# Embedding gather, three compressed interaction layers and a top MLP

A Trainium2 kernel in raw Bass, and a series of changes to it. Each change is traced through the code, then its result is given.

The batch is cut into `NP` = 16 pairs of 1024 columns. Pool gathers embedding rows into two `gath` buffers, 16 gathers to a pair, and `sp` stores each pair to `x0_dram` and reloads it in replicated layouts into `x_rep`, `x_rot` and the three-deep `m_rep`. Layer 0 forms field products partly from elementwise products and partly from squares of sums; layers 1 and 2 multiply tiles of `m_rep` by the previous state replicated in `rep[0]` and `rep[1]`, on the vector engine and Pool, and the tensor engine contracts the products with weights laid out by `by_tile`. The scalar engine applies the activations and replicates states, and the sums over `D` end in `z_sb` and feed the top MLP. Explicit semaphores order all queues.

## The inputs

The reference program's inputs, by name, type and shape:

~~~text
dense_ctx: float32 [1024, 16]
ids: int32 [1024, 32]
tbl_0: float32 [1000, 16]
tbl_1: float32 [12500, 16]
tbl_2: float32 [125000, 16]
tbl_3: float32 [12500, 16]
tbl_4: float32 [125000, 16]
tbl_5: float32 [1250, 16]
tbl_6: float32 [1000, 16]
tbl_7: float32 [1000, 16]
tbl_8: float32 [1250, 16]
tbl_9: float32 [125000, 16]
tbl_10: float32 [1000, 16]
tbl_11: float32 [12500, 16]
tbl_12: float32 [125000, 16]
tbl_13: float32 [125000, 16]
tbl_14: float32 [1000, 16]
tbl_15: float32 [1250, 16]
tbl_16: float32 [125000, 16]
tbl_17: float32 [12500, 16]
tbl_18: float32 [125000, 16]
tbl_19: float32 [12500, 16]
tbl_20: float32 [1000, 16]
tbl_21: float32 [12500, 16]
tbl_22: float32 [125000, 16]
tbl_23: float32 [125000, 16]
tbl_24: float32 [125000, 16]
tbl_25: float32 [1000, 16]
tbl_26: float32 [125000, 16]
tbl_27: float32 [1000, 16]
tbl_28: float32 [1250, 16]
tbl_29: float32 [1000, 16]
tbl_30: float32 [125000, 16]
tbl_31: float32 [12500, 16]
W_top1: float32 [208, 512]
b_top1: float32 [512]
W_top2: float32 [512, 256]
b_top2: float32 [256]
W_top3: float32 [256, 1]
L0_rec_W0: float32 [32, 32, 64]
L0_rec_W1: float32 [32, 64, 64]
L0_rec_W2: float32 [32, 64, 64]
~~~

## The kernel

This version passes the check below.

~~~python
from contextlib import ExitStack
import concourse.bass as bass
from concourse import mybir
F32 = mybir.dt.float32
I32 = mybir.dt.int32
U32 = mybir.dt.uint32
ALU = mybir.AluOpType
RELU = mybir.ActivationFunctionType.Relu
SQUARE = mybir.ActivationFunctionType.Square
AX_X = mybir.AxisListType.X
B, M, D = 1024, 32, 16
K = 64
Q = 4
CHUNK = 512
PAIR = 2 * CHUNK
NP = B * D // PAIR
BP = PAIR // D
BC = CHUNK // D
GPP = BP // Q
T = M // Q
ST = 4
XT = 2
QB = 2
RING = 4
POOL_RING = 2
M_BUFS = 3
POOL_FROM = 3
HG = GPP // 2
F1, F2 = 512, 256
NCTX = 16
SLOTS = [(1, 0)]
for _p in range(1, NP):
    SLOTS += [(1, _p), (2, _p - 1)]
SLOTS += [(2, NP - 1)]
NS = len(SLOTS)
SLOT_OF = {s: i for i, s in enumerate(SLOTS)}
def v0_units(i):
    return 3 if i >= POOL_FROM else 4
UNIT_BASE = [0]
for _i in range(NS):
    UNIT_BASE.append(UNIT_BASE[-1] + v0_units(_i) + 4)
SUMS_AT = [(3, 5), (4, 6)] + [(0, 3)] * NS
POOL_SEQ = [("x", 2)]
for _i in range(POOL_FROM, NS):
    POOL_SEQ.append(("u", _i))
    if SLOTS[_i][0] == 1 and SLOTS[_i][1] + 1 < NP:
        POOL_SEQ.append(("x", SLOTS[_i][1] + 1))
POOL_AT = {s: i for i, s in enumerate(POOL_SEQ)}
def build(nc, ids, limits, tables, wa, wb, wd, sel, selt, w1, w2, wt1, bt1, wt2, bt2, wt3, dense, out):
    ctx = ExitStack()
    with ctx:
        def sb(name, shape, dt=F32):
            return ctx.enter_context(nc.sbuf_tensor(name, shape, dt))
        def pb(name, shape):
            return ctx.enter_context(nc.psum_tensor(name, shape, F32))
        def sem(name):
            return ctx.enter_context(nc.semaphore(name))
        x0_dram = nc.dram_tensor("x0_scratch", [NP, 2 * M, PAIR], F32).ap()
        ids_sb = sb("ids_sb", [128, NP * GPP], I32)
        lim_sb = sb("lim_sb", [128, 2])
        rows_sb = sb("rows_sb", [128, NP * GPP], U32)
        gath = [sb(f"gath{i}", [128, GPP, D]) for i in range(2)]
        x0c = [sb(f"x0c{i}", [2 * M, CHUNK]) for i in range(2)]
        x_rep = sb("x_rep", [128, PAIR])
        x_rot = sb("x_rot", [128, XT, PAIR])
        xsq = sb("xsq", [2 * M, CHUNK])
        sums_sq = sb("sums_sq", [128, QB, PAIR])
        m_rep = sb("m_rep", [128, M_BUFS * T, PAIR])
        wa_sb = sb("wa_sb", [128, ST, K])
        wb_sb = sb("wb_sb", [128, ST, K])
        w0_sb = sb("w0_sb", [128, ST, K])
        wd_sb = sb("wd_sb", [2 * M, K])
        wdiag_sb = sb("wdiag_sb", [2 * M, K])
        sel_sb = sb("sel_sb", [2 * M, QB, 128])
        selt_sb = sb("selt_sb", [128, QB, 2 * M])
        w_sb = [None, sb("w1_sb", [128, 2, T, K]), sb("w2_sb", [128, 2, T, K])]
        b1_sb = sb("b1_sb", [128, F1 // 128])
        b2_sb = sb("b2_sb", [128, F2 // 128])
        wt3_sb = sb("wt3_sb", [128, F2 // 128])
        state = [sb(f"state{l}", [128, CHUNK]) for l in range(3)]
        z_sb = [sb(f"z{l}_sb", [128, NP, BC]) for l in range(3)]
        xb = [sb(f"xb{i}", [128, PAIR]) for i in range(2)]
        prod = sb("prod", [128, RING, 2, PAIR])
        prod_pool = sb("prod_pool", [128, POOL_RING, 2, PAIR])
        spare = (NP - 3) % M_BUFS * T
        z01 = m_rep[:, spare, :]
        z2c = m_rep[0:K + NCTX, spare + 1, :]
        wt2_sb = m_rep[:, spare + 2, :].rearrange("p (c f) -> p c f", f=F2)
        wt1a = m_rep[:, spare + 3, 0:F1]
        wt1b = m_rep[0:K + NCTX, spare + 3, F1:2 * F1]
        h1 = prod[:, 0:2, :, :].rearrange("p a b c -> p (a b) c")
        h2 = prod[:, 2, :, :]
        y_sb = prod[0:1, 3, 0, :]
        rep = [pb(f"rep{v}", [128, PAIR]) for v in range(2)]
        acc1 = pb("acc1", [128, CHUNK])
        acc2 = pb("acc2", [128, CHUNK])
        pair_sum = pb("pair_sum", [128, PAIR])
        acc0 = pair_sum[:, 0:CHUNK]
        acc_of = [acc0, acc1, acc2]
        top = [rep[0][:, 0:CHUNK], rep[0][:, CHUNK:PAIR], rep[1][:, 0:CHUNK], rep[1][:, CHUNK:PAIR]]
        ids_in = sem("ids_in")
        w0_in = sem("w0_in")
        w1_in = sem("w1_in")
        w2_in = sem("w2_in")
        top_in = sem("top_in")
        rows_ready = sem("rows_ready")
        w0_summed = sem("w0_summed")
        w0_ready = sem("w0_ready")
        diag_summed = sem("diag_summed")
        diag_ready = sem("diag_ready")
        gathered = [[sem(f"gathered{i}_{h}") for h in range(2)] for i in range(2)]
        x0_stored = sem("x0_stored")
        x0c_in = [sem(f"x0c_in{i}") for i in range(2)]
        x_in = sem("x_in")
        m_in = [[sem(f"m_in{i}_{j}") for j in range(T // 2)] for i in range(M_BUFS)]
        sums_ready = sem("sums_ready")
        sq_ready = sem("sq_ready")
        sq_used = sem("sq_used")
        xsq_ready = sem("xsq_ready")
        first_x = sem("first_x")
        first_rep = sem("first_rep")
        l0_done = sem("l0_done")
        rep0_ready = sem("rep0_ready")
        rep1_ready = sem("rep1_ready")
        xb_ready = sem("xb_ready")
        unit_ready = sem("unit_ready")
        unit_used = sem("unit_used")
        pool_ready = sem("pool_ready")
        pool_used = sem("pool_used")
        state_ready = [sem(f"state_ready{l}") for l in range(3)]
        z_ready = [sem(f"z_ready{l}") for l in range(3)]
        z_in = [sem(f"z_in{i}") for i in range(2)]
        top_ready = sem("top_ready")
        top_read = sem("top_read")
        y_ready = sem("y_ready")
        out_done = sem("out_done")
        def after(eng, s, count):
            if count > 0:
                eng.wait_ge(s, count)
        def m_tiles(p, t, n):
            first = p % M_BUFS * T + t
            return m_rep[:, first:first + n, :]
        def half_landed(eng, p, h):
            eng.wait_ge(gathered[p % 2][h], 16 * HG * (p // 2 + 1))
        def m_loaded(eng, p, j):
            eng.wait_ge(m_in[p % M_BUFS][j], 16 * Q * (p // M_BUFS + 1))
        def x_multiplied(eng, p):
            if p < 2:
                eng.wait_ge(first_x, p + 1)
            else:
                eng.wait_ge(pool_ready, POOL_AT[("x", p)] + 1)
        def slot_read(eng, i):
            eng.wait_ge(unit_ready, UNIT_BASE[i + 1])
            if i >= POOL_FROM:
                eng.wait_ge(pool_ready, POOL_AT[("u", i)] + 1)
        block = ctx.enter_context(nc.Block())
        @block.sync
        def _(sp):
            sp.dma_start(ids_sb[:, :], ids).then_inc(ids_in, 16)
            sp.dma_start(lim_sb[:, :], limits).then_inc(ids_in, 16)
            for p in range(NP):
                for h in range(2):
                    half_landed(sp, p, h)
                dst = x0_dram[p].rearrange("(again m) c -> again (m c)", again=2).rearrange("again (r c) -> r again c", c=PAIR // Q)
                src = gath[p % 2][:, :, :].rearrange("r g d -> r (g d)")
                sp.dma_start(dst, src[:, None, :].to_broadcast([128, 2, PAIR // Q])).then_inc(x0_stored, 16)
                sp.wait_ge(x0_stored, 16 * (p + 1))
                after(sp, l0_done, p - 1)
                for a in range(2):
                    sp.dma_start(x0c[p % 2][M * a:M * a + M, :],
                                 x0_dram[p, 0:M, CHUNK * a:CHUNK * a + CHUNK]).then_inc(x0c_in[p % 2], 16)
                if p > 0:
                    x_multiplied(sp, p - 1)
                rows = x0_dram[p, 0:1, :]
                src = bass.AP(rows.tensor, rows.offset, [[PAIR, M], [0, Q], [1, PAIR]])
                sp.dma_start(x_rep[:, :], src).then_inc(x_in, 16)
                for t in range(XT):
                    rows = x0_dram[p, 1 + Q * t:2 + Q * t, :]
                    src = bass.AP(rows.tensor, rows.offset, [[PAIR, M], [PAIR, Q], [1, PAIR]])
                    sp.dma_start(x_rot[:, t, :], src).then_inc(x_in, 16)
                if p >= M_BUFS:
                    slot_read(sp, SLOT_OF[(2, p - M_BUFS)])
                for j in range(T // 2):
                    for q in range(Q):
                        m = Q * 2 * j + q
                        rows = x0_dram[p, m:m + 1, :]
                        src = bass.AP(rows.tensor, rows.offset, [[0, M], [Q * PAIR, 2], [1, PAIR]])
                        dst = m_tiles(p, 2 * j, 2)[M * q:M * q + M]
                        sp.dma_start(dst, src).then_inc(m_in[p % M_BUFS][j], 16)
            slot_read(sp, SLOT_OF[(2, NP - 3)])
            for src, dst in ((wt1[0:2 * K, :], wt1a), (wt1[2 * K:3 * K + NCTX, :], wt1b), (wt2, wt2_sb), (wt3, wt3_sb[:, :]),
                             (bt1, b1_sb[:, :]), (bt2, b2_sb[:, :]), (dense, z2c[K:K + NCTX, :])):
                sp.dma_start(dst, src).then_inc(top_in, 16)
            for half in range(2):
                ps = slice(NP // 2 * half, NP // 2 * half + NP // 2)
                for l, dst in ((0, z01[0:K, :]), (1, z01[K:2 * K, :]), (2, z2c[0:K, :])):
                    sp.wait_ge(z_ready[l], ps.stop)
                    v = dst.rearrange("k (p a b) -> k p a b", a=2, b=BC)
                    for a in range(2):
                        sp.dma_start(v[:, ps, a, :], z_sb[l][K * a:K * a + K, ps, :]).then_inc(z_in[half], 16)
            sp.wait_ge(y_ready, Q)
            sp.dma_start(out.rearrange("b one -> one b"), y_sb).then_inc(out_done, 16)
            sp.wait_ge(out_done, 16)
        @block.gpsimd
        def _(pool):
            def gather(first, count):
                for n in range(first, min(first + count, NP * GPP)):
                    p, g = n // GPP, n % GPP
                    if g == 0:
                        after(pool, x0_stored, 16 * (p - 1))
                    if g == 0 or g == HG:
                        h = n // HG - 2
                        if h >= 0:
                            half_landed(pool, h // 2, h % 2)
                    pool.indirect_dma_start(
                        out=gath[p % 2][:, g, :], out_offset=None, in_=tables,
                        in_offset=bass.IndirectOffsetOnAxis(ap=rows_sb[:, n:n + 1], axis=0),
                    ).then_inc(gathered[p % 2][g // HG], 16)
            def product(at, in0, in1):
                if at < POOL_RING:
                    pool.wait_ge(l0_done, at + 1)
                else:
                    pool.wait_ge(pool_used, at - POOL_RING + 1)
                nc.gpsimd.tensor_tensor(prod_pool[:, at % POOL_RING], in0, in1[:, None, :].to_broadcast([128, 2, PAIR]),
                                        ALU.mult).then_inc(pool_ready, 1)
            def layer0_product(p):
                pool.wait_ge(x_in, 16 * (1 + XT) * (p + 1))
                product(POOL_AT[("x", p)], x_rot[:, :, :], x_rep)
            def unit(i):
                l, p = SLOTS[i]
                m_loaded(pool, p, T // 2 - 1)
                pool.wait_ge(xb_ready, i - POOL_FROM + 1)
                product(POOL_AT[("u", i)], m_tiles(p, T - 2, 2), xb[i % 2])
            pool.wait_ge(rows_ready, 1)
            gather(0, 56)
            layer0_product(2)
            gather(56, 16)
            ahead = 72
            for i in range(POOL_FROM, NS):
                l, p = SLOTS[i]
                if l == 1:
                    unit(i)
                    gather(ahead, 4)
                    if p + 1 < NP:
                        layer0_product(p + 1)
                    gather(ahead + 4, 2)
                    ahead += 6
                else:
                    gather(ahead, 5)
                    unit(i)
                    gather(ahead + 5, 5)
                    ahead += 10
        @block.vector
        def _(dve):
            dve.wait_ge(ids_in, 32)
            nc.vector.tensor_scalar(rows_sb[:, :], ids_sb[:, :], lim_sb[:, 0:1], lim_sb[:, 1:2],
                                    ALU.min, ALU.add).then_inc(rows_ready, 1)
            dve.wait_ge(w0_in, 5 * 16)
            nc.vector.tensor_tensor(w0_sb[:, 0:XT, :], wa_sb[:, 0:XT, :], wb_sb[:, 0:XT, :], ALU.add)
            nc.vector.tensor_tensor(wa_sb[:, XT:ST, :], wa_sb[:, XT:ST, :], wb_sb[:, XT:ST, :], ALU.add).then_inc(w0_summed, 1)
            dve.wait_ge(w0_summed, 1)
            nc.vector.tensor_scalar(w0_sb[:, XT:ST, :], wa_sb[:, XT:ST, :], 0.5, None, ALU.mult).then_inc(w0_ready, 1)
            dve.wait_ge(diag_summed, 1)
            nc.vector.tensor_tensor(wdiag_sb[:, :], wd_sb[:, :], acc1[0:2 * M, 0:K], ALU.subtract).then_inc(diag_ready, 1)
            def first_layer0(p):
                dve.wait_ge(x_in, 16 * (1 + XT) * (p + 1))
                nc.vector.tensor_tensor(prod_pool[:, p], x_rot[:, :, :], x_rep[:, None, :].to_broadcast([128, XT, PAIR]),
                                        ALU.mult).then_inc(first_x, 1)
            def unit(number, in0, in1):
                after(dve, unit_used, number - RING + 1)
                nc.vector.tensor_tensor(prod[:, number % RING], in0, in1[:, None, :].to_broadcast([128, 2, PAIR]),
                                        ALU.mult).then_inc(unit_ready, 1)
            def sum_d(l, p):
                dve.wait_ge(state_ready[l], p + 1)
                nc.vector.tensor_reduce(out=z_sb[l][:, p, :], in_=state[l][:, :].rearrange("k (b d) -> k b d", d=D),
                                        op=ALU.add, axis=AX_X).then_inc(z_ready[l], 1)
            first_layer0(0)
            dve.wait_ge(state_ready[0], 1)
            for v in range(2):
                for q in range(Q):
                    last = nc.vector.tensor_copy(rep[v][M * q:M * q + M, CHUNK:PAIR], state[0][K + M * v:K + M * v + M, :])
                last.then_inc(first_rep, 1)
            for i, (l, p) in enumerate(SLOTS):
                base, nv = UNIT_BASE[i], v0_units(i)
                if i >= POOL_FROM:
                    dve.wait_ge(xb_ready, i - POOL_FROM + 1)
                else:
                    dve.wait_ge(rep0_ready, i + 1)
                if i == 0:
                    dve.wait_ge(first_rep, 1)
                for u in range(nv):
                    m_loaded(dve, p, u)
                    unit(base + u, m_tiles(p, 2 * u, 2), rep[0])
                    if u == 1 and l == 1 and p < 2:
                        sum_d(0, p)
                    if u == 1 and l == 1 and p > 0:
                        sum_d(1, p - 1)
                dve.wait_ge(rep1_ready, i + 1)
                if i == 0:
                    dve.wait_ge(first_rep, 2)
                for u in range(T // 2):
                    m_loaded(dve, p, u)
                    unit(base + nv + u, m_tiles(p, 2 * u, 2), rep[1])
                    if i == 0 and u == 0:
                        first_layer0(1)
                    if u == 0 and l == 2 and p + 2 < NP:
                        sum_d(0, p + 2)
                    if u == 1 and l == 2 and p > 0:
                        sum_d(2, p - 1)
                    if u == 1 and i == NS - 1:
                        sum_d(1, NP - 1)
            sum_d(2, NP - 1)
            dve.wait_ge(top_ready, 2 * (F1 + F2) // 128 + 1)
            for j in range(2, Q):
                nc.vector.tensor_copy(y_sb[:, B // Q * j:B // Q * j + B // Q],
                                      top[0][M * j:M * j + 1, 0:B // Q]).then_inc(y_ready, 1)
        @block.scalar
        def _(act):
            for src, dst, signal in ((wa, wa_sb[:, :, :], w0_in), (wb, wb_sb[:, :, :], w0_in), (wd, wd_sb[:, :], w0_in),
                                     (selt, selt_sb[:, :, :], w0_in), (sel, sel_sb[:, :, :], w0_in),
                                     (w1, w_sb[1][:, :, :, :], w1_in), (w2, w_sb[2][:, :, :, :], w2_in)):
                act.dma_start(dst, src).then_inc(signal, 16)
            def relu_state(l, p):
                after(act, z_ready[l], p)
                if l < 2 and p > 0:
                    act.wait_ge(rep1_ready, SLOT_OF[(l + 1, p - 1)] + 1)
                nc.scalar.activation(state[l][:, :], acc_of[l][:, :], RELU).then_inc(state_ready[l], 1)
            def relu_slot(i):
                act.wait_ge(unit_used, UNIT_BASE[i + 1])
                if i >= POOL_FROM:
                    act.wait_ge(pool_used, POOL_AT[("u", i)] + 1)
                relu_state(*SLOTS[i])
            def relu0(p):
                act.wait_ge(l0_done, p + 1)
                relu_state(0, p)
            def square_x(p):
                act.wait_ge(x0c_in[p % 2], 32 * (p // 2 + 1))
                after(act, l0_done, p)
                nc.scalar.activation(xsq[:, :], x0c[p % 2][:, :], SQUARE).then_inc(xsq_ready, 1)
            def square(p, t):
                act.wait_ge(sums_ready, QB * p + t + 1)
                after(act, sq_used, p)
                nc.scalar.activation(sums_sq[:, t, :], pair_sum[:, :], SQUARE).then_inc(sq_ready, 1)
            def replicate(i, v, chunks=2):
                l, p = SLOTS[i]
                act.wait_ge(state_ready[l - 1], p + 1)
                for a in range(chunks):
                    for q in range(Q):
                        last = nc.scalar.copy(rep[v][M * q:M * q + M, CHUNK * a:CHUNK * a + CHUNK],
                                              state[l - 1][K * a + M * v:K * a + M * v + M, :])
                last.then_inc(rep1_ready if v else rep0_ready, 1)
            def copy_xb(i):
                if i < POOL_FROM:
                    return
                act.wait_ge(rep0_ready, i + 1)
                if i - 2 >= POOL_FROM:
                    act.wait_ge(pool_ready, POOL_AT[("u", i - 2)] + 1)
                nc.scalar.copy(xb[i % 2][:, :], rep[0][:, :]).then_inc(xb_ready, 1)
            square_x(0)
            square(0, 0)
            square(0, 1)
            relu0(0)
            replicate(0, 0, 1)
            replicate(0, 1, 1)
            for i, (l, p) in enumerate(SLOTS):
                nxt = p + 1 if l == 1 and p + 1 < NP else None
                if i > 0:
                    act.wait_ge(unit_ready, UNIT_BASE[i])
                    replicate(i, 1)
                if i == 0:
                    square_x(1)
                    square(1, 0)
                    square(1, 1)
                    relu0(1)
                elif i > 1 and nxt is not None:
                    square_x(nxt)
                    square(nxt, 0)
                if l == 2 and p + 2 < NP:
                    relu0(p + 2)
                at_once = 0 < i < NS - 1 and SLOTS[i + 1] == (2, SLOTS[i - 1][1])
                if at_once:
                    relu_slot(i - 1)
                if i + 1 < NS:
                    act.wait_ge(unit_ready, UNIT_BASE[i] + v0_units(i))
                    replicate(i + 1, 0)
                    copy_xb(i + 1)
                if i == 1:
                    square_x(nxt)
                    square(nxt, 0)
                    square(nxt, 1)
                elif i > 1 and nxt is not None:
                    square(nxt, 1)
                if i > 0 and not at_once:
                    relu_slot(i - 1)
            relu_slot(NS - 1)
            act.wait_ge(top_in, 7 * 16)
            g = 0
            for half in range(2):
                for mt in range(F1 // 128):
                    act.wait_ge(top_ready, g + 1)
                    nc.scalar.activation(h1[:, mt, CHUNK * half:CHUNK * half + CHUNK], top[g % 4], RELU,
                                         bias=b1_sb[:, mt:mt + 1]).then_inc(top_read, 1)
                    g += 1
            for half in range(2):
                for mt in range(F2 // 128):
                    act.wait_ge(top_ready, g + 1)
                    nc.scalar.activation(h2[:, mt, CHUNK * half:CHUNK * half + CHUNK], top[g % 4], RELU,
                                         bias=b2_sb[:, mt:mt + 1]).then_inc(top_read, 1)
                    g += 1
            act.wait_ge(top_ready, g + 1)
            for j in range(2):
                nc.scalar.copy(y_sb[:, B // Q * j:B // Q * j + B // Q],
                               top[0][M * j:M * j + 1, 0:B // Q]).then_inc(y_ready, 1)
        @block.tensor
        def _(pe):
            def pair_sums(p, t):
                n = QB * p + t
                pe.wait_ge(x0c_in[p % 2], 32 * (p // 2 + 1))
                if t == 0:
                    after(pe, state_ready[0], p)
                else:
                    pe.wait_ge(sq_ready, n)
                for a in range(2):
                    last = nc.tensor.matmul(pair_sum[:, CHUNK * a:CHUNK * a + CHUNK], sel_sb[M * a:M * a + M, t, :],
                                            x0c[p % 2][M * a:M * a + M, :], start=True, stop=True)
                last.then_inc(sums_ready, 1)
            def layer0(p):
                pe.wait_ge(sq_ready, QB * p + QB)
                for t in range(QB):
                    for a in range(2):
                        last = nc.tensor.matmul(acc0[K * a:K * a + K, :], w0_sb[:, XT + t, :],
                                                sums_sq[:, t, CHUNK * a:CHUNK * a + CHUNK], start=t == 0, stop=False)
                last.then_inc(sq_used, 1)
                x_multiplied(pe, p)
                at = p if p < 2 else POOL_AT[("x", p)] % POOL_RING
                for t in range(XT):
                    for a in range(2):
                        last = nc.tensor.matmul(acc0[K * a:K * a + K, :], w0_sb[:, t, :],
                                                prod_pool[:, at, t, CHUNK * a:CHUNK * a + CHUNK], start=False, stop=False)
                if p >= 2:
                    last.then_inc(pool_used, 1)
                pe.wait_ge(xsq_ready, p + 1)
                for a in range(2):
                    last = nc.tensor.matmul(acc0[K * a:K * a + K, :], wdiag_sb[M * a:M * a + M, :],
                                            xsq[M * a:M * a + M, :], start=False, stop=True)
                last.then_inc(l0_done, 1)
            def unit(acc, src, ws, start, stop, used):
                for k, w in enumerate(ws):
                    for a in range(2):
                        last = nc.tensor.matmul(acc[K * a:K * a + K, :], w, src[:, k, CHUNK * a:CHUNK * a + CHUNK],
                                                start=start and k == 0, stop=stop and k == 1)
                last.then_inc(used, 1)
            pe.wait_ge(w0_ready, 1)
            for t in range(QB):
                last = nc.tensor.matmul(acc1[0:2 * M, 0:K], selt_sb[:, t, :], w0_sb[:, XT + t, :], start=t == 0, stop=t == QB - 1)
            last.then_inc(diag_summed, 1)
            pair_sums(0, 0)
            pair_sums(0, 1)
            pe.wait_ge(diag_ready, 1)
            layer0(0)
            pe.wait_ge(w1_in, 16)
            pe.wait_ge(w2_in, 16)
            for i, (l, p) in enumerate(SLOTS):
                base, nv = UNIT_BASE[i], v0_units(i)
                acc, w = acc_of[l], w_sb[l]
                pooled = i >= POOL_FROM
                after(pe, state_ready[l], p)
                for n in range(nv + 4):
                    pe.wait_ge(unit_ready, base + n + 1)
                    v, u = (0, n) if n < nv else (1, n - nv)
                    unit(acc, prod[:, (base + n) % RING], [w[:, v, 2 * u + k, :] for k in range(2)],
                         n == 0, not pooled and n == nv + 3, unit_used)
                    if l == 1 and p + 1 < NP and n in SUMS_AT[i]:
                        pair_sums(p + 1, SUMS_AT[i].index(n))
                    if i == 0 and n == 6:
                        layer0(1)
                if pooled:
                    at = POOL_AT[("u", i)]
                    pe.wait_ge(pool_ready, at + 1)
                    unit(acc, prod_pool[:, at % POOL_RING], [w[:, 0, T - 2 + k, :] for k in range(2)], False, True, pool_used)
                if i > 0 and l == 1 and p + 1 < NP:
                    layer0(p + 1)
            pe.wait_ge(top_in, 7 * 16)
            g = 0
            for half in range(2):
                pe.wait_ge(z_in[half], 6 * 16)
                cols = slice(CHUNK * half, CHUNK * half + CHUNK)
                for mt in range(F1 // 128):
                    f = slice(128 * mt, 128 * mt + 128)
                    after(pe, top_read, g - 3)
                    nc.tensor.matmul(top[g % 4], wt1a[:, f], z01[:, cols], start=True, stop=False)
                    nc.tensor.matmul(top[g % 4], wt1b[:, f], z2c[:, cols], start=False, stop=True).then_inc(top_ready, 1)
                    g += 1
            for half in range(2):
                cols = slice(CHUNK * half, CHUNK * half + CHUNK)
                for mt in range(F2 // 128):
                    pe.wait_ge(top_read, max(g - 3, (half + 1) * (F1 // 128)))
                    for kt in range(F1 // 128):
                        last = nc.tensor.matmul(top[g % 4], wt2_sb[:, kt, 128 * mt:128 * mt + 128], h1[:, kt, cols],
                                                start=kt == 0, stop=kt == F1 // 128 - 1)
                    last.then_inc(top_ready, 1)
                    g += 1
            pe.wait_ge(top_read, g)
            for kt in range(F2 // 128):
                for j in range(Q):
                    last = nc.tensor.matmul(top[0][M * j:M * j + 1, 0:B // Q], wt3_sb[:, kt:kt + 1],
                                            h2[:, kt, B // Q * j:B // Q * j + B // Q],
                                            start=kt == 0, stop=kt == F2 // 128 - 1)
            last.then_inc(top_ready, 1)
def kernel(**inputs):
    import numpy as np
    import concourse.bacc as bacc
    from concourse.bass_utils import run_bass_kernel_spmd
    nc = bacc.Bacc("TRN2", target_bir_lowering=False, num_devices=1)
    tbls = [np.asarray(inputs[f"tbl_{f}"]) for f in range(M)]
    sizes = np.array([t.shape[0] for t in tbls])
    firsts = np.concatenate([[0], np.cumsum(sizes)[:-1]])
    w0 = np.asarray(inputs["L0_rec_W0"])
    k = np.arange(1, M // 2 + 1).reshape(ST, 1, Q) + np.zeros((1, M, 1), int)
    m = np.arange(M).reshape(1, M, 1) + np.zeros((ST, 1, Q), int)
    pm, ph = m.ravel(), (m + k).ravel() % M
    twice = (k.ravel() < M // 2).astype(np.float32)[:, None]
    def by_pair(a):
        return a.reshape(ST, 128, K).transpose(1, 0, 2)
    sel = np.zeros((M, ST * 128), np.float32)
    sel[pm, np.arange(ST * 128)] = 1
    sel[ph, np.arange(ST * 128)] = 1
    sel = sel.reshape(M, ST, 128)[:, XT:]
    def by_tile(w):
        return np.asarray(w).reshape(T, Q, 2, M, K).transpose(1, 3, 2, 0, 4).reshape(128, 2, T, K)
    def by_column(v, n):
        return np.asarray(v).reshape(n, 128).T
    ids = np.asarray(inputs["ids"]).reshape(NP, Q, GPP, M).transpose(3, 1, 0, 2).reshape(128, -1)
    args = {
        "ids": ids,
        "limits": np.repeat(np.stack([sizes - 1, firsts], 1).astype(np.float32), Q, axis=0),
        "tables": np.concatenate(tbls, axis=0),
        "wa": by_pair(w0[pm, ph]),
        "wb": by_pair(np.where(twice, w0[ph, pm], np.zeros_like(w0[ph, pm]))),
        "wd": np.tile(w0[np.arange(M), np.arange(M)], (2, 1)),
        "sel": np.tile(sel, (2, 1, 1)),
        "selt": np.tile(sel.transpose(2, 1, 0), (1, 1, 2)),
        "w1": by_tile(inputs["L0_rec_W1"]),
        "w2": by_tile(inputs["L0_rec_W2"]),
        "wt1": np.asarray(inputs["W_top1"]),
        "bt1": by_column(inputs["b_top1"], F1 // 128),
        "wt2": np.asarray(inputs["W_top2"]).reshape(F1 // 128, 128, F2).transpose(1, 0, 2),
        "bt2": by_column(inputs["b_top2"], F2 // 128),
        "wt3": by_column(inputs["W_top3"], F2 // 128),
        "dense": np.asarray(inputs["dense_ctx"]).T,
    }
    arrays, aps = {}, []
    for name, a in args.items():
        a = np.ascontiguousarray(a)
        arrays[f"in_{name}"] = a
        aps.append(nc.dram_tensor(f"in_{name}", a.shape, mybir.dt.from_np(a.dtype), kind="ExternalInput").ap())
    aps.append(nc.dram_tensor("out_y", (B, 1), F32, kind="ExternalOutput").ap())
    build(nc, *aps)
    r = run_bass_kernel_spmd(nc, [arrays], core_ids=[0])
    return r.results[0]["out_y"]
~~~

## The check

Each version is built for the chip and then run in the instruction-level simulator with its race detector on. The run must end, and the outputs must be finite and agree with the reference within bounds. A version can fail by a data race (a PSUM bank conflict among them), a semaphore race, a deadlock, NaN or inf, wrong values, a read of memory that it has not written, or a refusal by the build. The simulator fills memory that was never written with NaN and refuses most reads of bytes that still belong to an earlier tile.

## Change 1, to the kernel above

~~~diff
--- before.py
+++ after.py
@@ -25,7 +25,7 @@
 POOL_RING = 2
 M_BUFS = 3
 POOL_FROM = 3
-HG = GPP // 2
+IN_FLIGHT = 12
 F1, F2 = 512, 256
 NCTX = 16
 SLOTS = [(1, 0)]
@@ -108,7 +108,7 @@
         w0_ready = sem("w0_ready")
         diag_summed = sem("diag_summed")
         diag_ready = sem("diag_ready")
-        gathered = [[sem(f"gathered{i}_{h}") for h in range(2)] for i in range(2)]
+        gathered = [sem(f"gathered{i}") for i in range(2)]
         x0_stored = sem("x0_stored")
         x0c_in = [sem(f"x0c_in{i}") for i in range(2)]
         x_in = sem("x_in")
@@ -140,8 +140,6 @@
         def m_tiles(p, t, n):
             first = p % M_BUFS * T + t
             return m_rep[:, first:first + n, :]
-        def half_landed(eng, p, h):
-            eng.wait_ge(gathered[p % 2][h], 16 * HG * (p // 2 + 1))
         def m_loaded(eng, p, j):
             eng.wait_ge(m_in[p % M_BUFS][j], 16 * Q * (p // M_BUFS + 1))
         def x_multiplied(eng, p):
@@ -159,8 +157,7 @@
             sp.dma_start(ids_sb[:, :], ids).then_inc(ids_in, 16)
             sp.dma_start(lim_sb[:, :], limits).then_inc(ids_in, 16)
             for p in range(NP):
-                for h in range(2):
-                    half_landed(sp, p, h)
+                sp.wait_ge(gathered[p % 2], 16 * GPP * (p // 2 + 1))
                 dst = x0_dram[p].rearrange("(again m) c -> again (m c)", again=2).rearrange("again (r c) -> r again c", c=PAIR // Q)
                 src = gath[p % 2][:, :, :].rearrange("r g d -> r (g d)")
                 sp.dma_start(dst, src[:, None, :].to_broadcast([128, 2, PAIR // Q])).then_inc(x0_stored, 16)
@@ -208,14 +205,13 @@
                     p, g = n // GPP, n % GPP
                     if g == 0:
                         after(pool, x0_stored, 16 * (p - 1))
-                    if g == 0 or g == HG:
-                        h = n // HG - 2
-                        if h >= 0:
-                            half_landed(pool, h // 2, h % 2)
+                    if n >= IN_FLIGHT:
+                        landed = n - IN_FLIGHT
+                        pool.wait_ge(gathered[landed // GPP % 2], 16 * (landed // GPP // 2 * GPP + landed % GPP + 1))
                     pool.indirect_dma_start(
                         out=gath[p % 2][:, g, :], out_offset=None, in_=tables,
                         in_offset=bass.IndirectOffsetOnAxis(ap=rows_sb[:, n:n + 1], axis=0),
-                    ).then_inc(gathered[p % 2][g // HG], 16)
+                    ).then_inc(gathered[p % 2], 16)
             def product(at, in0, in1):
                 if at < POOL_RING:
                     pool.wait_ge(l0_done, at + 1)
~~~

The change gives each `gath` buffer one `gathered` semaphore in place of two, and makes each gather from gather 12 (counted from 0) on wait for the gather `IN_FLIGHT` places earlier. Two things are to be checked: whether the count that `gather` waits for can be reached only once gather `landed` is complete, and whether `16 * GPP * (p // 2 + 1)` covers exactly the gathers that the store of `gath` reads.

With `n = 12`, `landed` is 0, so Pool waits for `gathered[0]` to reach `16 * (0 + 0 + 1)`, which is 16. By then it has issued gathers 0 to 11 with no wait on any of them. All twelve belong to pair 0, and each adds 16 to that one semaphore. The page "DMA: Bandwidth & Descriptors" of the Trainium skill says that the 16 comes from engines that finish independently, and that transfers in flight on one semaphore can fill each other's count. Early engine increments of gathers 1 to 11 can help to supply the 16 while gather 0 is incomplete.

For the store, 16 gathers of 16 make 256 per pair. Gathers of pair `p + 2` wait for `x0_stored` at `16 * (p + 1)`, behind the store of `p`. The store's count therefore covers exactly its own and earlier gathers.

The wait in `gather` protects no bytes, since gather 12 writes its own column, so a chip's data would not be harmed. The check still refuses a wait that different gathers can satisfy: a semaphore race on `gathered[0]`.

Verdict: it fails with a semaphore race.

Result: the version failed with a semaphore race.

~~~text
SemaphoreRace: Pool (I-563) waits for semaphore $110 gathered0 >= 16, which can be met by Pool (I-527) (incremented it to 16) and also by Pool (I-560) (incremented it to 192): on hardware the wait may pass after either.
~~~

## Change 2, to the kernel above

~~~diff
--- before.py
+++ after.py
@@ -25,7 +25,7 @@
 POOL_RING = 2
 M_BUFS = 3
 POOL_FROM = 3
-HG = GPP // 2
+IN_FLIGHT = 12
 F1, F2 = 512, 256
 NCTX = 16
 SLOTS = [(1, 0)]
@@ -108,7 +108,7 @@
         w0_ready = sem("w0_ready")
         diag_summed = sem("diag_summed")
         diag_ready = sem("diag_ready")
-        gathered = [[sem(f"gathered{i}_{h}") for h in range(2)] for i in range(2)]
+        gathered = [sem(f"gathered{i}") for i in range(2)]
         x0_stored = sem("x0_stored")
         x0c_in = [sem(f"x0c_in{i}") for i in range(2)]
         x_in = sem("x_in")
@@ -140,8 +140,6 @@
         def m_tiles(p, t, n):
             first = p % M_BUFS * T + t
             return m_rep[:, first:first + n, :]
-        def half_landed(eng, p, h):
-            eng.wait_ge(gathered[p % 2][h], 16 * HG * (p // 2 + 1))
         def m_loaded(eng, p, j):
             eng.wait_ge(m_in[p % M_BUFS][j], 16 * Q * (p // M_BUFS + 1))
         def x_multiplied(eng, p):
@@ -159,8 +157,7 @@
             sp.dma_start(ids_sb[:, :], ids).then_inc(ids_in, 16)
             sp.dma_start(lim_sb[:, :], limits).then_inc(ids_in, 16)
             for p in range(NP):
-                for h in range(2):
-                    half_landed(sp, p, h)
+                sp.wait_ge(gathered[p % 2], 16 * GPP * (p // 2 + 1))
                 dst = x0_dram[p].rearrange("(again m) c -> again (m c)", again=2).rearrange("again (r c) -> r again c", c=PAIR // Q)
                 src = gath[p % 2][:, :, :].rearrange("r g d -> r (g d)")
                 sp.dma_start(dst, src[:, None, :].to_broadcast([128, 2, PAIR // Q])).then_inc(x0_stored, 16)
@@ -208,14 +205,10 @@
                     p, g = n // GPP, n % GPP
                     if g == 0:
                         after(pool, x0_stored, 16 * (p - 1))
-                    if g == 0 or g == HG:
-                        h = n // HG - 2
-                        if h >= 0:
-                            half_landed(pool, h // 2, h % 2)
                     pool.indirect_dma_start(
                         out=gath[p % 2][:, g, :], out_offset=None, in_=tables,
                         in_offset=bass.IndirectOffsetOnAxis(ap=rows_sb[:, n:n + 1], axis=0),
-                    ).then_inc(gathered[p % 2][g // HG], 16)
+                    ).then_inc(gathered[p % 2], 16)
             def product(at, in0, in1):
                 if at < POOL_RING:
                     pool.wait_ge(l0_done, at + 1)
~~~

The change gives each `gath` buffer one `gathered` semaphore in place of two, and removes the waits on landed gathers from `gather`. Two things are to be checked: whether the `x0_stored` wait alone bounds the gathers outstanding on the Pool queue and protects `gath` from early overwriting, and whether `gathered[p % 2]` reaches `16 * GPP * (p // 2 + 1)` only when all gathers of `p` have landed.

For the first gather of pair `p`, Pool runs `after(pool, x0_stored, 16 * (p - 1))`, so the store of pair `p - 2` is complete. That store followed the wait for all gathers of `p - 2`. Its reads of `gath[p % 2]` are over before new writes begin, and only pairs `p - 1` and `p`, 32 gathers, can be outstanding. `sp` waits after every store, so `x0_stored` never has two stores in flight.

A gather of 128 rows takes 128 data and 16 completion descriptors per side, 16 bytes each; 32 gathers need 73,728 bytes. The Trainium skill, in "DMA: Bandwidth & Descriptors" and the SBUF sizes, gives each ring 16 partitions of 16 KiB, or 262,144 bytes. The queue is bounded.

Each pair adds `16 * GPP` = 256 to its semaphore. When `sp` waits for `16 * GPP * (p // 2 + 1)`, the gathers issued on that semaphore sum to at most that number, because pair `p + 2` stays behind the store that follows this wait. Every one of them must have landed.

Verdict: it passes the check.

Result: the version passed the check.

## Change 3, on top of change 2

~~~diff
--- before.py
+++ after.py
@@ -25,7 +25,6 @@
 POOL_RING = 2
 M_BUFS = 3
 POOL_FROM = 3
-IN_FLIGHT = 12
 F1, F2 = 512, 256
 NCTX = 16
 SLOTS = [(1, 0)]
@@ -179,9 +178,9 @@
                     slot_read(sp, SLOT_OF[(2, p - M_BUFS)])
                 for j in range(T // 2):
                     for q in range(Q):
-                        m = Q * 2 * j + q
+                        m = T * q + 2 * j
                         rows = x0_dram[p, m:m + 1, :]
-                        src = bass.AP(rows.tensor, rows.offset, [[0, M], [Q * PAIR, 2], [1, PAIR]])
+                        src = bass.AP(rows.tensor, rows.offset, [[0, M], [1, 2 * PAIR]])
                         dst = m_tiles(p, 2 * j, 2)[M * q:M * q + M]
                         sp.dma_start(dst, src).then_inc(m_in[p % M_BUFS][j], 16)
             slot_read(sp, SLOT_OF[(2, NP - 3)])
~~~

The change loads two adjacent rows of `x0_dram` into each `m_rep` tile pair, starting at `T * q + 2 * j`, and removes an unused constant. Two things are to be checked: whether the source pattern `[[0, M], [1, 2 * PAIR]]` fills the two tiles of `m_tiles(p, 2 * j, 2)` in order, and whether each row in `m_rep` meets its own weights as `by_tile` lays them out.

In `x0_dram[p]` rows are `PAIR` = 1024 elements apart, so 2048 contiguous elements from row `m` are rows `m` and `m + 1`. The destination `m_tiles(p, 2 * j, 2)` is two adjacent tiles, contiguous in each partition. Row `T * q + 2 * j` fills tile `2 * j` and the next row fills tile `2 * j + 1`; the highest row is 24 + 7 = 31. The loads are in order and in range, and block `q`, tile `t` of `m_rep` now holds row `8 * q + t`.

`by_tile` still reshapes the first axis as `(T, Q)`, so block `q`, tile `t` of `w_sb` holds the weights of row `4 * t + q`. The two indices agree only where `7 * q = 3 * t`, which is `(0, 0)` and `(3, 7)`: two of 32 rows.

At block 1, tile 0 the product uses row 8 of the embeddings, and the matmul contracts it with the weights of row 1. Both `w1` and `w2` go through `by_tile`, so layers 1 and 2 sum wrong terms for 30 of 32 rows and the output has wrong values.

Verdict: it gives wrong values.

Result: the version gave wrong values.

~~~text
output 0 (1024, 1): relative error 5.077e-01 (under 2e-2 is asked for); farthest at (554, 0): -1.1327381134033203 for 32.341590881347656
~~~

## Change 4, on top of change 2

~~~diff
--- before.py
+++ after.py
@@ -25,7 +25,7 @@
 POOL_RING = 2
 M_BUFS = 3
 POOL_FROM = 3
-IN_FLIGHT = 12
+HG = GPP // 2
 F1, F2 = 512, 256
 NCTX = 16
 SLOTS = [(1, 0)]
@@ -179,9 +179,9 @@
                     slot_read(sp, SLOT_OF[(2, p - M_BUFS)])
                 for j in range(T // 2):
                     for q in range(Q):
-                        m = Q * 2 * j + q
+                        m = T * q + 2 * j
                         rows = x0_dram[p, m:m + 1, :]
-                        src = bass.AP(rows.tensor, rows.offset, [[0, M], [Q * PAIR, 2], [1, PAIR]])
+                        src = bass.AP(rows.tensor, rows.offset, [[0, M], [1, 2 * PAIR]])
                         dst = m_tiles(p, 2 * j, 2)[M * q:M * q + M]
                         sp.dma_start(dst, src).then_inc(m_in[p % M_BUFS][j], 16)
             slot_read(sp, SLOT_OF[(2, NP - 3)])
@@ -520,7 +520,7 @@
     sel[ph, np.arange(ST * 128)] = 1
     sel = sel.reshape(M, ST, 128)[:, XT:]
     def by_tile(w):
-        return np.asarray(w).reshape(T, Q, 2, M, K).transpose(1, 3, 2, 0, 4).reshape(128, 2, T, K)
+        return np.asarray(w).reshape(Q, T, 2, M, K).transpose(0, 3, 2, 1, 4).reshape(128, 2, T, K)
     def by_column(v, n):
         return np.asarray(v).reshape(n, 128).T
     ids = np.asarray(inputs["ids"]).reshape(NP, Q, GPP, M).transpose(3, 1, 0, 2).reshape(128, -1)
~~~

The change loads adjacent rows of `x0_dram` into each `m_rep` tile pair, reorders the weights in `by_tile`, and replaces one unused constant with another. Two things are to be checked: whether partition block `q` and tile `t` stand for the same row in `m_rep` and in `by_tile`, and whether the source of `2 * PAIR` contiguous elements is a valid match for the destination `m_tiles(p, 2 * j, 2)`.

The load for block `q`, pair `j` starts at `m = T * q + 2 * j` and takes two adjacent rows, so block `q`, tile `t` of `m_rep` holds row `8 * q + t`. `by_tile` splits the first weight axis as `(Q, T)`, so its index is also `8 * q + t`. The transpose `(0, 3, 2, 1, 4)` gives partition `32 * q + h`, then half, tile and `K`. Half and `h` match `rep[v]`, which holds state row `32 * v + h` in every block. Each of the 32 rows meets its own weights once, on the vector units and on Pool's tiles `T - 2` and `T - 1` alike.

The source gives each of 32 partitions one run of 2048 elements, and the destination is two adjacent tiles of 1024, contiguous in the partition. Counts and order agree, and the last row read is 31 of the 64 in `x0_dram[p]`. Each `j` still has four loads adding 16, so `m_loaded` waits for the full 64 per pass. `HG` is not read by any line here.

Verdict: it passes the check.

Result: the version passed the check.

## Change 5, to the kernel above

~~~diff
--- before.py
+++ after.py
@@ -527,7 +527,7 @@
     sel[ph, np.arange(ST * 128)] = 1
     sel = sel.reshape(M, ST, 128)[:, XT:]
     def by_tile(w):
-        return np.asarray(w).reshape(T, Q, 2, M, K).transpose(1, 3, 2, 0, 4).reshape(128, 2, T, K)
+        return np.asarray(w).reshape(Q, T, 2, M, K).transpose(0, 3, 2, 1, 4).reshape(128, 2, T, K)
     def by_column(v, n):
         return np.asarray(v).reshape(n, 128).T
     ids = np.asarray(inputs["ids"]).reshape(NP, Q, GPP, M).transpose(3, 1, 0, 2).reshape(128, -1)
~~~

The change makes `by_tile` split the first axis of the weights as `Q` by `T` instead of `T` by `Q`, with the transpose adjusted. Two things are to be checked: whether the half index and the `M` index in `w_sb` still match the rows held in `rep[0]` and `rep[1]`, and whether block `q`, tile `t` of `w_sb` names the row that `sp` loads into `m_rep` there.

The new transpose `(0, 3, 2, 1, 4)` of a `(Q, T, 2, M, K)` array yields `(Q, M, 2, T, K)`. Partition `32 * q + h` therefore has `h` from the `M` axis, and the next index is the half. `replicate` puts state row `32 * v + h` at that same partition of `rep[v]`, for each of the four blocks. Half and `M` index still match.

On the first axis, block `q`, tile `t` of `w_sb` now names row `8 * q + t`. `sp` loads with `m = Q * 2 * j + q`, and the source step `Q * PAIR` puts row `m` in tile `2 * j` and row `m + 4` in tile `2 * j + 1`. Block `q`, tile `t` of `m_rep` therefore holds row `4 * t + q`. The two agree only when `7 * q = 3 * t`, at `(0, 0)` and `(3, 7)`.

In block 1, tile 0 the product is built from row 1, while the matmul applies the weights of row 8. This misplaces 30 of 32 rows in layers 1 and 2, and the output has wrong values.

Verdict: it gives wrong values.

Result: the version gave wrong values.

~~~text
output 0 (1024, 1): relative error 4.910e-01 (under 2e-2 is asked for); farthest at (543, 0): 36.879024505615234 for 6.409341812133789
~~~

## Change 6, on top of change 4

~~~diff
--- before.py
+++ after.py
@@ -108,7 +108,7 @@
         w0_ready = sem("w0_ready")
         diag_summed = sem("diag_summed")
         diag_ready = sem("diag_ready")
-        gathered = [sem(f"gathered{i}") for i in range(2)]
+        gathered = [[sem(f"gathered{i}_{h}") for h in range(2)] for i in range(2)]
         x0_stored = sem("x0_stored")
         x0c_in = [sem(f"x0c_in{i}") for i in range(2)]
         x_in = sem("x_in")
@@ -140,6 +140,8 @@
         def m_tiles(p, t, n):
             first = p % M_BUFS * T + t
             return m_rep[:, first:first + n, :]
+        def half_landed(eng, p, h):
+            eng.wait_ge(gathered[p % 2][h], 16 * HG * (p // 2 + 1))
         def m_loaded(eng, p, j):
             eng.wait_ge(m_in[p % M_BUFS][j], 16 * Q * (p // M_BUFS + 1))
         def x_multiplied(eng, p):
@@ -157,7 +159,8 @@
             sp.dma_start(ids_sb[:, :], ids).then_inc(ids_in, 16)
             sp.dma_start(lim_sb[:, :], limits).then_inc(ids_in, 16)
             for p in range(NP):
-                sp.wait_ge(gathered[p % 2], 16 * GPP * (p // 2 + 1))
+                for h in range(2):
+                    half_landed(sp, p, h)
                 dst = x0_dram[p].rearrange("(again m) c -> again (m c)", again=2).rearrange("again (r c) -> r again c", c=PAIR // Q)
                 src = gath[p % 2][:, :, :].rearrange("r g d -> r (g d)")
                 sp.dma_start(dst, src[:, None, :].to_broadcast([128, 2, PAIR // Q])).then_inc(x0_stored, 16)
@@ -208,7 +211,7 @@
                     pool.indirect_dma_start(
                         out=gath[p % 2][:, g, :], out_offset=None, in_=tables,
                         in_offset=bass.IndirectOffsetOnAxis(ap=rows_sb[:, n:n + 1], axis=0),
-                    ).then_inc(gathered[p % 2], 16)
+                    ).then_inc(gathered[p % 2][g // HG], 16)
             def product(at, in0, in1):
                 if at < POOL_RING:
                     pool.wait_ge(l0_done, at + 1)
~~~

The change splits each `gathered` semaphore into one per half of a `gath` buffer, and makes `sp` wait for both halves before its store. Two things are to be checked: whether each half's count reaches `16 * HG * (p // 2 + 1)` only when that half of `p` has landed, and whether `gather`, held only by `x0_stored`, cannot overwrite `gath` early or overfill the Pool queue.

Gather `g` adds 16 to `gathered[p % 2][g // HG]`, and `HG` is 8, so columns 0 to 7 count on one semaphore and 8 to 15 on the other. Each gains 128 per pair. `half_landed` waits for `16 * HG * (p // 2 + 1)`. Gathers of pair `p + 2` are issued only after the store of `p`, which follows these waits, so the increments issued on each semaphore total at most the awaited count. Reaching it requires every gather of that half. `sp` waits for both halves, and the store reads just those 16 columns.

Before gather 0 of pair `p`, Pool needs `x0_stored` at `16 * (p - 1)`, so the store of `p - 2` has finished reading `gath[p % 2]`, and that store had waited for the earlier writes. Two pairs, 32 gathers, can be outstanding. At 144 descriptors of 16 bytes a side they take 73,728 bytes, under the 262,144 of a ring of 16 partitions by 16 KiB that the Trainium skill gives in "DMA: Bandwidth & Descriptors" and its SBUF sizes.

Verdict: it passes the check.

Result: the version passed the check.
